# A change to a kernel

A Trainium2 kernel in raw Bass. Each change is traced through the code before it is run; then its result is given, and at the end why.

## The reference

~~~python
import numpy as np
import jax
import jax.numpy as jnp
def _softmax(x, axis=-1):
    return jax.nn.softmax(x, axis=axis)
def _gelu(x):
    return jax.nn.gelu(x, approximate=True)
def _silu(x):
    return jax.nn.silu(x)
def _sigmoid(x):
    return jax.nn.sigmoid(x)
def _layernorm(x, axis=-1, eps=1e-05):
    m = jnp.mean(x, axis=axis, keepdims=True)
    v = jnp.var(x, axis=axis, keepdims=True)
    return (x - m) / jnp.sqrt(v + eps)
def _scatter_add(tgt, idx, src, axis=0):
    return tgt.at[idx].add(src)
def _segment_sum(src, seg, n):
    return jax.ops.segment_sum(src, seg, n)
kernel_name = 'mk_sandwich_d1_jaxref_r4_043234'
def setup_inputs(seed: int=0):
    np.random.seed(seed)
    _w = jnp.asarray
    def _L0_attn_setup():
        import jax, jax.numpy as jnp
        import numpy as np
        D_MODEL = 256
        N_HEADS = 32
        HEAD_DIM = D_MODEL // N_HEADS
        EPS = 1e-05
        key = jax.random.key(seed)
        ks = jax.random.split(key, 6)
        B, S = (2, 512)
        scale = 1.0 / np.sqrt(D_MODEL)
        return {'x': jax.random.normal(ks[0], (B, S, D_MODEL), dtype=jnp.float32), 'Wqkv_w': jax.random.normal(ks[1], (3 * D_MODEL, D_MODEL), dtype=jnp.float32) * scale, 'Wqkv_b': jax.random.normal(ks[2], (3 * D_MODEL,), dtype=jnp.float32) * 0.01, 'gn_w': jnp.ones((D_MODEL,), dtype=jnp.float32), 'gn_b': jnp.zeros((D_MODEL,), dtype=jnp.float32), 'out_w': jax.random.normal(ks[3], (D_MODEL, D_MODEL), dtype=jnp.float32) * scale, 'out_b': jax.random.normal(ks[4], (D_MODEL,), dtype=jnp.float32) * 0.01}
    _L0_attn_in = _L0_attn_setup()
    def _L0_ffn_setup():
        import jax, jax.numpy as jnp
        import numpy as np
        TOP_K = 2
        def _ffn(x, gw, uw, dw):
            return jax.nn.silu(x @ gw.T) * (x @ uw.T) @ dw.T
        key = jax.random.key(seed)
        ks = jax.random.split(key, 8)
        w = lambda k, shape: jax.random.normal(k, shape, jnp.float32) * 0.02
        return dict(x=jax.random.normal(ks[0], (4, 512, 256), jnp.float32), gate_w=w(ks[1], (8, 256)), expert_gate=w(ks[2], (8, 704, 256)), expert_up=w(ks[3], (8, 704, 256)), expert_down=w(ks[4], (8, 256, 704)), shared_gate=w(ks[5], (704, 256)), shared_up=w(ks[6], (704, 256)), shared_down=w(ks[7], (256, 704)))
    _L0_ffn_in = _L0_ffn_setup()
    _d = {'L0_attn_x': _L0_attn_in['x'], 'L0_attn_Wqkv_w': _L0_attn_in['Wqkv_w'], 'L0_attn_Wqkv_b': _L0_attn_in['Wqkv_b'], 'L0_attn_gn_w': _L0_attn_in['gn_w'], 'L0_attn_gn_b': _L0_attn_in['gn_b'], 'L0_attn_out_w': _L0_attn_in['out_w'], 'L0_attn_out_b': _L0_attn_in['out_b'], 'L0_ffn_gate_w': _L0_ffn_in['gate_w'], 'L0_ffn_expert_gate': _L0_ffn_in['expert_gate'], 'L0_ffn_expert_up': _L0_ffn_in['expert_up'], 'L0_ffn_expert_down': _L0_ffn_in['expert_down'], 'L0_ffn_shared_gate': _L0_ffn_in['shared_gate'], 'L0_ffn_shared_up': _L0_ffn_in['shared_up'], 'L0_ffn_shared_down': _L0_ffn_in['shared_down']}
    _x0 = _d['L0_attn_x']
    _d['L0_attn_x'] = jax.random.normal(jax.random.fold_in(jax.random.key(seed), 1), (8, 512, 256), dtype=_x0.dtype)
    del _x0
    return _d
def reference(L0_attn_x, L0_attn_Wqkv_w, L0_attn_Wqkv_b, L0_attn_gn_w, L0_attn_gn_b, L0_attn_out_w, L0_attn_out_b, L0_ffn_gate_w, L0_ffn_expert_gate, L0_ffn_expert_up, L0_ffn_expert_down, L0_ffn_shared_gate, L0_ffn_shared_up, L0_ffn_shared_down):
    def _L0_attn_ref(x, Wqkv_w, Wqkv_b, gn_w, gn_b, out_w, out_b):
        import jax, jax.numpy as jnp
        import numpy as np
        D_MODEL = 256
        N_HEADS = 32
        HEAD_DIM = D_MODEL // N_HEADS
        EPS = 1e-05
        B, S, Dm = x.shape
        H, Dh = (N_HEADS, HEAD_DIM)
        qkv = x @ Wqkv_w.T + Wqkv_b
        qkv = qkv.reshape(B, S, 3, H, Dh)
        q, k, v = (qkv[:, :, 0], qkv[:, :, 1], qkv[:, :, 2])
        a = jnp.einsum('bthd,bshd->bhts', q, k)
        ctx = jnp.einsum('bhts,bshd->bthd', a, v)
        g = ctx.transpose(0, 2, 3, 1)
        mean = g.mean(axis=(2, 3), keepdims=True)
        var = ((g - mean) ** 2).mean(axis=(2, 3), keepdims=True)
        gh = (g - mean) * jax.lax.rsqrt(var + EPS)
        gh = gh * gn_w.reshape(H, Dh, 1) + gn_b.reshape(H, Dh, 1)
        ctx = gh.transpose(0, 3, 1, 2).reshape(B, S, Dm)
        return ctx @ out_w.T + out_b
    def _L0_ffn_ref(x, gate_w, expert_gate, expert_up, expert_down, shared_gate, shared_up, shared_down):
        import jax, jax.numpy as jnp
        import numpy as np
        TOP_K = 2
        def _ffn(x, gw, uw, dw):
            return jax.nn.silu(x @ gw.T) * (x @ uw.T) @ dw.T
        B, S, H = x.shape
        xf = x.reshape(-1, H)
        T = xf.shape[0]
        E = expert_gate.shape[0]
        shared = _ffn(xf, shared_gate, shared_up, shared_down)
        logits = xf @ gate_w.T
        probs = jax.nn.softmax(logits, axis=-1)
        topw, topi = jax.lax.top_k(probs, TOP_K)
        topw = topw / (topw.sum(-1, keepdims=True) + 1e-20)
        comb = jnp.zeros((T, E), xf.dtype).at[jnp.arange(T)[:, None], topi].add(topw)
        def body(acc, ws):
            gw, uw, dw, wcol = ws
            return (acc + _ffn(xf, gw, uw, dw) * wcol[:, None], None)
        routed, _ = jax.lax.scan(body, jnp.zeros_like(xf), (expert_gate, expert_up, expert_down, comb.T))
        return (shared + routed).reshape(B, S, H)
    x = L0_attn_x
    x = x + _layernorm(_L0_attn_ref(_layernorm(x, axis=-1), L0_attn_Wqkv_w, L0_attn_Wqkv_b, L0_attn_gn_w, L0_attn_gn_b, L0_attn_out_w, L0_attn_out_b), axis=-1)
    x = x + _layernorm(_L0_ffn_ref(_layernorm(x, axis=-1), L0_ffn_gate_w, L0_ffn_expert_gate, L0_ffn_expert_up, L0_ffn_expert_down, L0_ffn_shared_gate, L0_ffn_shared_up, L0_ffn_shared_down), axis=-1)
    return x
_drawn_inputs = setup_inputs
def setup_inputs(seed=0):
    import zlib
    import numpy as np
    out = dict(_drawn_inputs(seed))
    spreads = {'L0_attn_gn_w': (1.0, 0.2), 'L0_attn_gn_b': (0.0, 0.1)}
    factors = {}
    for name, (base, spread) in spreads.items():
        noise = np.random.default_rng([zlib.crc32(name.encode()), seed]).standard_normal(out[name].shape)
        drawn = base * np.exp(spread * noise) if base else spread * noise
        out[name] = jnp.asarray(drawn.astype(out[name].dtype))
    for name, factor in factors.items():
        out[name] = (out[name] * factor).astype(out[name].dtype)
    return out
~~~

## The kernel

This version passes the check below. Parts that the changes do not touch are left out, as marked.

~~~python
from contextlib import ExitStack
import concourse.bass as bass
from concourse import mybir
F32 = mybir.dt.float32
F16 = mybir.dt.float16
I32 = mybir.dt.int32
ALU = mybir.AluOpType
ACT = mybir.ActivationFunctionType
AX = mybir.AxisListType
P = 128
B, S, D = 8, 512, 256
HD = 8
TOK = B * S
NT = S // P
KD = D // P
E = 8
F = 704
FC = 6
GU = 2 * F
GJ = GU // P
TW = 256
TT = TW // P
NTILE = 2 * TOK // TW + E - 1
NCOL = NTILE * TT
NTB = TOK // P
EPS = 1e-5
X_SCALE = 2.0 ** 11
# ... lines 28 to 45 stand in the diff
    second = USES_SECOND if not isinstance(b, int) or b >= 0 else []
    return sorted(first + second)
def build(nc, x_in, Wqkv, bqkv, gn_w, gn_b, Wout, bout, gate_w, eg, eu, ed, sg, su, sd, out):
    xf = x_in.rearrange("b s d -> (b s) d")
    of = out.rearrange("b s d -> (b s) d")
    with ExitStack() as ctx:
        def sb(name, cols, dt=F32, parts=P):
            return ctx.enter_context(nc.sbuf_tensor(name, [parts, cols], dt))
        def sem(name):
            return ctx.enter_context(nc.semaphore(name))
        xn2_d = nc.dram_tensor("xn2_d", (TOK, D), F32, kind="Internal").ap()
        x2_d = nc.dram_tensor("x2_d", (TOK, D), F32, kind="Internal").ap()
        acc_d = nc.dram_tensor("acc_d", (TOK + P, D), F32, kind="Internal").ap()
        wgu = sb("wgu", NSLOT * SLOT_GU, F16)
        wdn = sb("wdn", NSLOT * SLOT_DN, F16)
        att = sb("att", 5120)
        xres = att[:, 0:1024].rearrange("p (t d) -> p t d", t=NT)
        xn = att[:, 1024:2048].rearrange("p (t d) -> p t d", t=NT)
        kv = att[:, 1024:3072].rearrange("p (t c) -> p t c", t=NT)
        orow = att[:, 2048:3072].rearrange("p (t d) -> p t d", t=NT)
        xT = att[:, 3072:4096].rearrange("p (k s) -> p k s", k=KD)
        qT = att[:, 4096:5120].rearrange("p (k s) -> p k s", k=KD)
        xhl = sb("xhl", 2 * KD * S, F16)
        xhl_v = xhl[:, :].rearrange("p (h k s) -> p h k s", h=2, k=KD)
        attw = sb("attw", 2816)
        wqkvT = attw[:, 0:1536].rearrange("p (k c) -> p k c", k=KD)
        woT = attw[:, 1536:2048].rearrange("p (k c) -> p k c", k=KD)
        kvb = attw[:, 2048:2560]
# ... lines 74 to 85 left out
        state = sb("state", KD * P)
        logits = sb("logits", NTB * E)
# ... lines 88 to 91 left out
        st6a, mva, vea, rstda = (sb(f"{name}", 4 * NT * w) for name, w in (("st6", 6), ("mv", 2), ("ve", 1), ("rstd", 1)))
        st6, mv, ve, rstd = ([arr[:, NT * w * n:NT * w * (n + 1)] for n in range(4)] for arr, w in ((st6a, 6), (mva, 2), (vea, 1), (rstda, 1)))
# ... lines 94 to 101 stand in the diff
        posi = sb("posi", 2 * NTB, I32)
        wts = sb("wts", 2 * NTB)
# ... lines 104 to 108 left out
        stg_gu = wgu[:, E * SLOT_GU:].bitcast(F32).rearrange("p (j d) -> p j d", j=GJ)
        stg_dn = wdn[:, E * SLOT_DN:].bitcast(F32).rearrange("p (t f) -> p t f", t=KD)
        last_gu = att[:, 0:2816].rearrange("p (j d) -> p j d", j=GJ)
        last_dn = att[:, 2816:4352].rearrange("p (t f) -> p t f", t=KD)
# ... lines 113 to 120 left out
        cmb_shift = [small[:, 16 + NT * r:16 + NT * (r + 1)] for r in range(4)]
        lo_col = gst[:, 0:4]
        wslot = upper[:, 0:NCOL]
        idx_s = ones[:, 0:NCOL].bitcast(I32)
        xg = attw[:, 0:1024].rearrange("p (r t d) -> p r t d", r=2, t=TT)
# ... lines 126 to 132 stand in the diff
        wait_passed = sem("wait_passed")
        setup_loaded = sem("setup_loaded")
# ... lines 135 to 139 left out
        x2_made = sem("x2_made")
        xn2_made = sem("xn2_made")
        x2_stored = sem("x2_stored")
# ... lines 143 to 147 left out
        att_done = sem("att_done")
# ... lines 149 to 158 left out
        kv_made = sem("kv_made")
# ... lines 160 to 168 left out
        max_made = sem("max_made")
# ... lines 170 to 174 left out
        gu_done = sem("gu_done")
# ... lines 176 to 179 left out
        dn_done = sem("dn_done")
# ... lines 181 to 199 left out
        idxs_made = sem("idxs_made")
# ... lines 201 to 214 stand in the diff
        def slot_gu(slot, h, k, j, n=1):
            return wgu[:, bass.ds(slot * SLOT_GU + ((h * KD + k) * GJ + j) * P, n * P)]
# ... lines 217 to 220 left out
        def passed(eng):
            eng.sem_inc(wait_passed, 1)
# ... lines 223 to 229 stand in the diff
            return att_ps[n % 2]
        def bank_ready(pe, b, n):
            here = [m for m in uses(b) if m < n and m % 2 == n % 2]
            if not here and isinstance(b, int) and b < 0:
                return
            rnd, m = (b, here[-1]) if here else (b - 1, [m for m in uses(b - 1) if m % 2 == n % 2][-1])
            s, per, count = READ[m]
            pe.wait_ge(s, (rnd + 1 if m in USES_FIRST else rnd) * per + count)
        def use_done(eng, b, n):
            before = 0 if isinstance(b, int) and b < 0 else len(USES_FIRST) + b * (len(USES_FIRST) + len(USES_SECOND))
# ... lines 240 to 246 stand in the diff
        def xg_ps(r):
# ... lines 248 to 252 left out
        def _(sp):
# ... lines 254 to 256 left out
            sp.dma_start(att[0:2, 2304:2432], bqkv[0:D].rearrange("(k p) -> k p", p=P)).then_inc(wqkv_staged, 16)
            sp.dma_start(att[0:2, 2432:2560], gn_w.rearrange("(k p) -> k p", p=P)).then_inc(wqkv_staged, 16)
            sp.dma_start(att[0:2, 2560:2688], gn_b.rearrange("(k p) -> k p", p=P)).then_inc(wqkv_staged, 16)
            sp.dma_start(kvb, bqkv[D:3 * D].rearrange("(o n) -> o n", o=1).to_broadcast([P, 2 * D])).then_inc(setup_loaded, 16)
            sp.dma_start(outb, bout.rearrange("(o n) -> o n", o=1).to_broadcast([P, D])).then_inc(setup_loaded, 16)
            def load_stage(g_src, u_src, d_src, gu, dn):
                n5 = 5 * P
                sp.dma_start(gu[:, 0:5, :], g_src[0:n5].rearrange("(j p) d -> p j d", p=P)).then_inc(stage_loaded, 16)
                sp.dma_start(gu[:, 5:10, :], u_src[0:n5].rearrange("(j p) d -> p j d", p=P)).then_inc(stage_loaded, 16)
                sp.dma_start(gu[0:64, 10, :], g_src[n5:F]).then_inc(stage_loaded, 16)
                sp.dma_start(gu[64:P, 10, :], u_src[n5:F]).then_inc(stage_loaded, 16)
                sp.dma_start(dn[:, :, 0:F], d_src.rearrange("(t p) f -> p t f", p=P)).then_inc(stage_loaded, 16)
                sp.dma_start(dn[:, :, F:F + 64], d_src[:, n5:F].rearrange("(t p) f -> p t f", p=P)).then_inc(stage_loaded, 16)
# ... lines 270 to 272 left out
            def load_x(b):
                sp.dma_start(xn, xf[bass.ds(b * S, S), :].rearrange("(t p) d -> p t d", p=P)).then_inc(x_loaded, 16)
# ... lines 275 to 277 left out
            def batch(b):
                if not isinstance(b, int) or b > 0:
# ... lines 280 to 289 stand in the diff
                    if not isinstance(b, int) or b < B - 2:
                        use_done(sp, b, STATE)
# ... lines 292 to 299 left out
            sp.dma_start(acc_d[TOK:TOK + P, :], xf[0:P, :]).then_inc(setup_loaded, 16)
# ... lines 301 to 310 left out
            sp.wait_ge(x2_stored, B * 16)
# ... lines 312 to 314 left out
            sp.wait_ge(prep_lo, B * NG)
# ... lines 316 to 343 stand in the diff
            g.memset(ident[:, :], 0.0).then_inc(link_p, 1)
# ... lines 345 to 366 left out
            def root(n, b, cols):
# ... lines 368 to 381 stand in the diff
                    if step[0] == "lno_stats":
                        root(LNO, b, NT)
# ... lines 384 to 391 left out
            def remainders(j, h, first):
                if not first:
                    pool.wait_ge(onehot_lo_made, j - 1)
                g.tensor_copy(lo_col[:, 2 * h:2 * h + 2], lof.rearrange("p (m j) -> p m j", m=2)[:, :, bass.ds(j, 1)]).then_inc(lo_col_made, 1)
# ... lines 396 to 445 left out
        def _(act):
# ... lines 447 to 450 left out
            for n in range(8):
                act.wait_ge(setup_turned, n + 1)
                src = att_bank(n)
# ... lines 454 to 471 left out
            def hidden_hi(t, c):
                q = t * FC + c
                act.wait_ge(h_made, q + 3)
                act.wait_ge(dn_done, q + 1)
# ... lines 476 to 482 left out
            def y_out(t, u, slot, routed=None):
                act.wait_ge(dn_done, FC + (t + 1) * FC)
# ... lines 485 to 490 left out
                for tt in range(TT):
                    by = scale_of(slot, 2) if routed is None else yw[:, tt:tt + 1]
                    ins = a.activation(ysb[:, tt * D:(tt + 1) * D], y_bank(u, tt), ACT.Copy, scale=by)
# ... lines 494 to 506 stand in the diff
                act.wait_ge(prep_turned, s * NG + n + 1)
                act.wait_ge(scale_made, s + 1)
                passed(act)
                src = prep_ps[n % 2]
                if what == "gu":
                    a.activation(slot_gu(s, 0, k, j, w), src[:, 0:w * P], ACT.Copy, scale=pw[:, 4:5]).then_inc(prep_hi, 1)
                else:
                    dst = wdn[:, bass.ds(s * SLOT_DN + j * 2 * D, 4 * D)].rearrange("p (c h d) -> p c h d", c=2, h=2)[:, :, 0, :]
                    a.activation(dst, src[:, :].rearrange("p (c d) -> p c d", c=2), ACT.Copy, scale=pw[:, 5:6]).then_inc(prep_hi, 1)
# ... lines 516 to 531 stand in the diff
                    if kind == "prep":
                        prep(b, step[1])
                    if kind == "lno_apply":
# ... lines 535 to 550 stand in the diff
            batch(0)
            with act.Fori(1, B - 1) as b:
# ... lines 553 to 559 stand in the diff
                if step[0] == "route_probs":
# ... lines 561 to 600 left out
            def deviation(g, r):
                act.wait_ge(cmb_ve, GB * g + r + 1)
# ... lines 603 to 617 stand in the diff
            pe.sem_inc(dn_done, FC)
            pe.wait_ge(const_made, 6)
            pe.wait_ge(wqkv_staged, 96)
            for n in range(8):
                wait(pe, setup_copied, n - 1)
                dst = att_bank(n)
                if n < 6:
                    k, j = n // 3, 2 * (n % 3)
                    for jj in range(2):
                        src = att[:, (j + jj) * D + k * P:(j + jj) * D + (k + 1) * P]
                        ins = te.transpose(dst[:, jj * P:(jj + 1) * P], src, ident[:, :])
                elif n == 6:
                    for k in range(KD):
                        for j in range(2):
                            src = att[:, 1536 + j * D + k * P:1536 + j * D + (k + 1) * P]
# ... lines 633 to 640 left out
            def gate_up(t, c, slot, x, x_sem, x_count):
# ... lines 642 to 653 left out
                ins.then_inc(gu_done, 1)
            def down(t, u, c, slot, tiles_out=2):
# ... lines 656 to 667 left out
                ins.then_inc(dn_done, 1)
            def ffn_step(kind, n, t0, b):
                t, c = t0 + n // FC, n % FC
# ... lines 671 to 677 stand in the diff
                if n == 0:
# ... lines 679 to 689 left out
            def turn(b, n, rows, made, count):
                pe.wait_ge(made, count)
                for k in range(KD):
                    bank_ready(pe, b, n + k)
                    for t in range(NT):
                        ins = te.transpose(att_bank(n + k)[:, t * P:(t + 1) * P], rows[:, t, k * P:(k + 1) * P], ident[:, :])
                    ins.then_inc(att_done, 1)
# ... lines 697 to 703 stand in the diff
                    if kind == "q":
                        pe.wait_ge(xT1a_made, b + 2)
                        pe.wait_ge(xT1b_made, b + 2)
                        for m in range(KD):
                            bank_ready(pe, b, QU + m)
                            for k in range(KD):
# ... lines 710 to 720 stand in the diff
                        for m in range(KD):
                            for t in range(NT):
                                ins = te.matmul(att_bank(STATE)[:, m * P:(m + 1) * P], kv[:, t, m * P:(m + 1) * P],
                                                kv[:, t, D + m * P:D + (m + 1) * P], start=(t == 0), stop=(t == NT - 1))
                        ins.then_inc(att_done, 1)
                    if kind == "ctx":
                        pe.wait_ge(state_made, b + 1)
                        pe.wait_ge(q_made, KD * (b + 1))
                        for m in range(KD):
                            bank_ready(pe, b, CTX + m)
                            te.matmul(att_bank(CTX + m)[:, :], state[:, m * P:(m + 1) * P], qT[:, m, :], start=True, stop=True).then_inc(att_done, 1)
                    if kind == "group_mean":
                        pe.wait_ge(gstat_made, 2 * b + 1)
                        bank_ready(pe, b, GMEAN)
                        te.matmul(att_bank(GMEAN)[:, 0:4], mask[:, :], gst[:, 0:4], start=True, stop=True).then_inc(att_done, 1)
                    if kind == "group_var":
                        pe.wait_ge(gstat_made, 2 * b + 2)
                        bank_ready(pe, b, GVAR)
                        te.matmul(att_bank(GVAR)[:, 0:2], mask[:, :], gst[:, 8:10], start=True, stop=True).then_inc(att_done, 1)
                    if kind == "out":
                        pe.wait_ge(ctxn_made, KD * (b + 1))
                        for h in range(2):
# ... lines 743 to 747 left out
                            ins.then_inc(att_done, 1)
# ... lines 749 to 752 left out
                    if kind == "logits":
# ... lines 754 to 760 left out
                        ins.then_inc(att_done, 1)
            batch(-1)
            batch(0)
            with pe.Fori(1, B - 1) as b:
                batch(b)
# ... lines 766 to 772 stand in the diff
                if kind == "route_slots":
# ... lines 774 to 776 left out
                    te.matmul(att_ps[0][:, 256:512], ones[:, :], r_m, start=True, stop=True).then_inc(counted, 1)
# ... lines 778 to 802 left out
            def routed(i, r, slot, before, turn=True, later=None):
                t = 2 * B + i
                def gu(c):
# ... lines 806 to 848 left out
        def _(dve):
            v = nc.vector
            dve.sem_inc(h_made, 2)
            dve.sem_inc(lo_made, 2)
# ... lines 853 to 859 stand in the diff
                links[0] += 1
# ... lines 861 to 863 left out
            def stats(src, b, n, base):
# ... lines 865 to 871 left out
                v.tensor_scalar(ve[n][:, :], mv[n].rearrange("p (t s) -> p t s", s=2)[:, :, 1], EPS, None, ALU.add).then_inc(ve_made[n], 1)
# ... lines 873 to 884 left out
            def hidden_lo(t, c):
# ... lines 886 to 890 left out
                if c < FC - 1:
                    v.tensor_tensor(lo, h, hi, ALU.subtract).then_inc(lo_made, 1)
# ... lines 893 to 913 stand in the diff
                v.tensor_scalar(scale_of(s, 0), pw[:, 2:3], 2.0 ** -14 / X_SCALE, None, ALU.mult)
                v.tensor_scalar(scale_of(s, 1), pw[:, 0:1], 2.0 ** -17 / X_SCALE, None, ALU.mult)
                l2(v.scalar_tensor_tensor(out=pw[:, 6:7], in0=pw[:, 2:3], scalar=pw[:, 2:3], in1=pw[:, 3:4], op0=ALU.mult, op1=ALU.mult))
                v.tensor_scalar(scale_of(s, 2), pw[:, 6:7], 2.0 ** -11, None, ALU.mult).then_inc(scale_made, 1)
            def prep(s, n):
# ... lines 919 to 927 left out
            def batch(b):
                links[0] = 0
                base = link_base(b)
# ... lines 931 to 937 stand in the diff
                        stats(xn, b, LN1, base)
# ... lines 939 to 958 stand in the diff
                        prep(b, step[1])
# ... lines 960 to 968 left out
                    if kind == "group_mean":
                        use_done(dve, b, GMEAN)
                        v.tensor_scalar(gst[:, 4:8], att_bank(GMEAN)[:, 0:4], 1.0 / HD, None, ALU.mult).then_inc(gmean_made, 1)
# ... lines 972 to 974 left out
                    if kind == "group_var":
                        use_done(dve, b, GVAR)
                        v.scalar_tensor_tensor(out=gst[:, 12:14], in0=att_bank(GVAR)[:, 0:2], scalar=1.0 / HD, in1=g3[:, 1, :, 1],
                                               op0=ALU.mult, op1=ALU.add).then_inc(gvar_made, 1)
                        dve.wait_ge(gvar_made, b + 1)
                        v.tensor_scalar(ve[GN][:, 0:KD], gst[:, 12:14], EPS, None, ALU.add).then_inc(ve_made[GN], 1)
                    if kind == "ctx_norm":
                        dve.wait_ge(rstd_made[GN], b + 1)
                        linked(v.tensor_tensor(gst[:, 12:14], rstd[GN][:, 0:KD], colv[:, 2:4], ALU.mult), base)
                        linked(v.tensor_tensor(gst[:, 14:16], g3[:, 1, :, 0], gst[:, 12:14], ALU.mult), base)
# ... lines 985 to 991 stand in the diff
                                ins = v.tensor_tensor(orow[:, t, :], att_bank(OUT + h)[:, (t % 2) * D:(t % 2 + 1) * D], outb, ALU.add)
# ... lines 993 to 1000 left out
                    if kind == "x2":
                        dve.wait_ge(o_scaled, NT * (b + 1))
                        dve.wait_ge(xres_loaded, 16 * (b + 1))
                        v.tensor_tensor(att[:, 0:1024], att[:, 0:1024], att[:, 2048:3072], ALU.add).then_inc(x2_made, 1)
                        dve.wait_ge(x2_made, b + 1)
                        stats(xres, b, LN2, base)
                    if kind == "ln2_apply":
# ... lines 1008 to 1016 stand in the diff
                            v.scalar_tensor_tensor(out=xhl_v[:, 1, k, :], in0=xT[:, k, :], scalar=X_SCALE, in1=xhl_v[:, 0, k, :],
# ... lines 1018 to 1043 left out
                rl(v.tensor_tensor(te8(dst), rev_b, by_tile(mr), ALU.is_equal))
            links[0] = 0
# ... lines 1046 to 1055 stand in the diff
                    prep(B, step[1])
                if kind == "route_probs":
                    dve.wait_ge(logits_made, B)
                    rl(v.tensor_reduce(ms, te8(logits[:, :]), AX.X, ALU.max))
                    v.tensor_tensor(te8(r_t), te8(logits[:, :]), by_tile(ms), ALU.subtract).then_inc(diff_made, 1)
# ... lines 1061 to 1066 left out
                if kind == "route_top2":
# ... lines 1068 to 1070 left out
                    v.tensor_tensor(r_m, r_o1, r_o2, ALU.add).then_inc(m_made, 1)
# ... lines 1072 to 1134 left out
            def routed(i, r, slot, before, turn=True):
                t = 2 * B + i
                def gu(c):
# ... lines 1138 to 1154 left out
                v.tensor_scalar(yw[:, 0:TT], wslot[:, bass.ds(i * TT, TT)], scale_of(slot, 2), None, ALU.mult).then_inc(yw_made, 1)
# ... lines 1156 to 1166 left out
            routed(NTILE - 1, 0, s2, True, turn=False)
            hidden_lo(2 * B + NTILE - 1, 5)
# ... lines 1169 to 1177 stand in the diff
                for t in range(NT):
                    ins = v.bn_aggr(mv[r][:, 2 * t:2 * t + 2], st6[r][:, 6 * t:6 * t + 6])
                ins.then_inc(cmb_link, 1)
                dve.wait_ge(cmb_link, n * CL + 2)
                v.tensor_scalar(ve[r][:, :], mv[r].rearrange("p (t s) -> p t s", s=2)[:, :, 1], EPS, None, ALU.add).then_inc(cmb_ve, 1)
# ... lines 1183 to 1187 left out
                v.scalar_tensor_tensor(out=cmb_shift[r], in0=mv[r].rearrange("p (t s) -> p t s", s=2)[:, :, 0], scalar=-1.0, in1=rstd[r][:, :],
                                       op0=ALU.mult, op1=ALU.mult).then_inc(cmb_nmr, 1)
# ... lines 1190 to 1196 stand in the diff
                    if r > 0:
# ... lines 1198 to 1217 left out
~~~

## The check

Each version is built for the chip and then run in the instruction-level simulator with its race detector on. The run must end, and the outputs must be finite and agree with the reference within bounds. A version can fail by a data race, a semaphore race, a deadlock, NaN or inf, wrong values, a read of memory that it has not written, or a refusal by the build. The simulator fills memory that was never written with NaN and refuses most reads of bytes that still belong to an earlier tile.

## Change 1, to the kernel above

~~~diff
--- before.py
+++ after.py
@@ -28,18 +28,23 @@
 SLOT_GU = 2 * KD * GU
 SLOT_DN = FC * 2 * D
 NSLOT = E + 1
-ORDER = [("ln1_stats",), ("ctx",), ("G", 0), ("ln1_apply",), ("channel_stats",), ("G", 1), ("group_mean",), ("turn1",), ("G", 2), ("D", 0),
-         ("group_var",), ("G", 3), ("D", 1), ("ctx_norm",), ("G", 4), ("D", 2), ("out",), ("prep_max",), ("G", 5), ("D", 3), ("lno_stats",), ("q",),
-         ("G", 6), ("D", 4), ("lno_apply",), ("prep_scale",), ("prep", 0), ("G", 7), ("D", 5), ("x2",), ("kv",), ("prep", 1), ("G", 8), ("D", 6),
-         ("prep", 2), ("prep", 3), ("ln2_apply",), ("state",), ("G", 9), ("D", 7), ("prep", 4), ("prep", 5), ("turn2",), ("G", 10), ("D", 8),
-         ("prep", 6), ("prep", 7), ("logits",), ("G", 11), ("D", 9), ("prep", 8), ("D", 10), ("D", 11)]
-FIRST_HALF = ("ln1_stats", "ln1_apply", "turn1", "q", "kv", "state")
-TAIL = [("G", 0), ("route_probs",), ("G", 1), ("route_top1",), ("G", 2), ("D", 0), ("G", 3), ("D", 1), ("route_top2",), ("G", 4), ("D", 2),
-        ("G", 5), ("D", 3), ("route_slots",), ("G", 6), ("D", 4), ("route_positions",), ("G", 7), ("D", 5), ("route_invert",), ("prep_max",), ("G", 8), ("D", 6),
-        ("prep_scale",), ("prep", 0), ("prep", 1), ("G", 9), ("D", 7), ("prep", 2), ("prep", 3), ("G", 10), ("D", 8), ("prep", 4),
-        ("prep", 5), ("G", 11), ("D", 9), ("prep", 6), ("prep", 7), ("prep", 8), ("D", 10), ("D", 11)]
-CTX, GMEAN, TURN1, GVAR, OUT, QU, KVU, STATE, TURN2, LOGIT = 0, 2, 3, 5, 6, 8, 10, 14, 15, 17
-USES_FIRST = [TURN1, TURN1 + 1, QU, QU + 1, KVU, KVU + 1, KVU + 2, KVU + 3, STATE]
+ORDER = [("ln1_stats",), ("G", 0), ("H", 0), ("ctx",), ("ctx_out",), ("G", 1), ("channel_stats",), ("H", 1), ("group_mean",), ("G", 2), ("group_var",),
+         ("D", 0), ("H", 2), ("G", 3), ("D", 1), ("ctx_norm",), ("H", 3), ("out",), ("ln1_apply",), ("out_out",), ("G", 4), ("D", 2), ("H", 4),
+         ("lno_stats",), ("turn1",), ("turn1_out",), ("G", 5), ("D", 3), ("H", 5), ("prep_max", 0), ("q",), ("lno_apply",), ("q_out",),
+         ("G", 6), ("D", 4), ("H", 6), ("x2",), ("prep_max", 1), ("kv", 0), ("kv_out", 0), ("G", 7), ("D", 5), ("H", 7), ("prep_max", 2), ("kv", 1), ("kv_out", 1),
+         ("G", 8), ("D", 6), ("H", 8), ("ln2_apply",), ("prep_max", 3), ("kv", 2), ("kv_out", 2), ("turn2",), ("kv", 3), ("kv_out", 3), ("prep_scale",),
+         ("turn2_out",), ("G", 9), ("D", 7), ("H", 9), ("prep", 0), ("logits",), ("logits_out",), ("state",), ("state_out",), ("prep", 1), ("prep", 2),
+         ("G", 10), ("D", 8), ("H", 10), ("prep", 3), ("prep", 4), ("G", 11), ("D", 9), ("H", 11), ("prep", 5), ("xhl",), ("prep", 6), ("D", 10), ("prep", 7),
+         ("D", 11), ("prep", 8)]
+FIRST_HALF = ("ln1_stats", "ln1_apply", "turn1", "turn1_out", "q", "q_out", "kv", "kv_out", "state", "state_out")
+TAIL = [("G", 0), ("route_probs",), ("H", 0), ("G", 1), ("route_top1",), ("H", 1), ("G", 2), ("D", 0), ("H", 2), ("G", 3), ("D", 1), ("route_top2",), ("H", 3),
+        ("G", 4), ("D", 2), ("H", 4), ("G", 5), ("D", 3), ("route_slots",), ("H", 5), ("G", 6), ("D", 4), ("route_positions",), ("H", 6),
+        ("G", 7), ("D", 5), ("route_invert",), ("H", 7), ("prep_max", 0), ("prep_max", 1), ("prep_max", 2), ("prep_max", 3), ("G", 8), ("D", 6), ("H", 8),
+        ("prep_scale",), ("prep", 0), ("prep", 1), ("G", 9), ("D", 7), ("H", 9), ("prep", 2), ("prep", 3), ("G", 10), ("D", 8), ("H", 10), ("prep", 4),
+        ("prep", 5), ("G", 11), ("D", 9), ("H", 11), ("prep", 6), ("prep", 7), ("prep", 8), ("D", 10), ("D", 11)]
+CTX, GMEAN, GVAR, OUT, TURN1, QU, TURN2, LOGIT, STATE = 0, 2, 3, 4, 6, 8, 13, 16, 17
+KV_USES = [10, 11, 12, 15]
+USES_FIRST = [TURN1, TURN1 + 1, QU, QU + 1] + KV_USES + [STATE]
 USES_SECOND = [CTX, CTX + 1, GMEAN, GVAR, OUT, OUT + 1, TURN2, TURN2 + 1, LOGIT]
 def uses(b):
     first = USES_FIRST if not isinstance(b, int) or b < B - 1 else []
@@ -94,8 +99,8 @@
         nmr = sb("nmr", NT)
         mhalf = sb("mhalf", NT)
         gst = sb("gst", 16)
-        mx = sb("mx", 2)
-        mxa = sb("mxa", 2)
+        mx = sb("mx", 4)
+        mxa = sb("mxa", 4)
         pw = sb("pw", 8)
         small = sb("small", 176)
         tokf = sb("tokf", NTB)
@@ -126,7 +131,10 @@
         xt16 = att[:, 0:1024].bitcast(F16).rearrange("p (r h k s) -> p r h k s", r=2, h=2, k=KD)
         GB = 4
         NGRP = B // GB
-        cmb = wgu[:, 0:GB * 4096].bitcast(F32).rearrange("p (r a t d) -> p r a t d", r=GB, a=2, t=NT)
+        y_rows = wgu[:, 0:B * 2048].bitcast(F32).rearrange("p (n t d) -> p n t d", n=B, t=NT)
+        x2_rows = wdn[:, 0:B * 2048].bitcast(F32).rearrange("p (n t d) -> p n t d", n=B, t=NT)
+        def rows_of(arr, g, r):
+            return arr[:, bass.ds(GB * g + r, 1)].rearrange("p n t d -> p (n t) d")
         ps = [ctx.enter_context(nc.psum_tensor(f"ps{i}", [P, 512], F32)) for i in range(8)]
         gu_ps, y_ps, att_ps, prep_ps = ps[0:2], ps[2:4], ps[4:6], ps[6:8]
         const_made = sem("const_made")
@@ -201,14 +209,15 @@
         yw_made = sem("yw_made")
         scattered = sem("scattered")
         y_added = sem("y_added")
-        cmb_loaded = [sem(f"cmb_loaded{r}") for r in range(4)]
+        x2_loaded = [sem(f"x2_loaded{r}") for r in range(4)]
+        acc_loaded = [sem(f"acc_loaded{r}") for r in range(4)]
         cmb_link = sem("cmb_link")
         cmb_ve = sem("cmb_ve")
         cmb_sd = sem("cmb_sd")
         cmb_nmr = sem("cmb_nmr")
         cmb_norm = sem("cmb_norm")
         out_made = sem("out_made")
-        out_stored = [sem(f"out_stored{r}") for r in range(4)]
+        out_stored = sem("out_stored")
         def wait(eng, s, value):
             if not (isinstance(value, int) and value <= 0):
                 eng.wait_ge(s, value)
@@ -223,7 +232,7 @@
         READ = {LOGIT: (logits_made, 1, 1), STATE: (state_made, 1, 1), GMEAN: (gmean_made, 1, 1), GVAR: (gvar_made, 1, 1)}
         for k, (s1, s2) in enumerate(((xT1a_made, xT2a_made), (xT1b_made, xT2b_made))):
             READ |= {TURN1 + k: (s1, 1, 1), TURN2 + k: (s2, 1, 1), QU + k: (q_made, KD, k + 1), CTX + k: (ctx_made, KD, k + 1), OUT + k: (o_made, 2, k + 1)}
-        READ |= {KVU + t: (kv_made, NT, t + 1) for t in range(NT)}
+        READ |= {KV_USES[t]: (kv_made, NT, t + 1) for t in range(NT)}
         def y_bank(u, tt):
             return (y_ps, att_ps)[u][tt][:, 0:D]
         def att_bank(n):
@@ -240,7 +249,7 @@
             eng.wait_ge(att_done, before + uses(b).index(n) + 1)
         def steps(b):
             for step in ORDER:
-                first, shared = step[0] in FIRST_HALF, step[0] in ("G", "D")
+                first, shared = step[0] in FIRST_HALF, step[0] in ("G", "D", "H")
                 if isinstance(b, int) and (b < 0 and not first or b == 0 and shared or b == B - 1 and first):
                     continue
                 yield step
@@ -280,10 +289,10 @@
                     sp.wait_ge(xn2_stored, b * 16)
                     use_done(sp, b - 1, TURN2 + 1)
                 sp.dma_start(xres, xf[bass.ds(b * S, S), :].rearrange("(t p) d -> p t d", p=P)).then_inc(xres_loaded, 16)
+                sp.wait_ge(x2_made, b + 1)
+                sp.dma_start(x2_d[bass.ds(b * S, S), :].rearrange("(t p) d -> p t d", p=P), xres).then_inc(x2_stored, 16)
                 if not isinstance(b, int) or b > 0:
                     store_shared(2 * b - 2)
-                sp.wait_ge(x2_made, b + 1)
-                sp.dma_start(x2_d[bass.ds(b * S, S), :].rearrange("(t p) d -> p t d", p=P), xres).then_inc(x2_stored, 16)
                 sp.wait_ge(xn2_made, b + 1)
                 sp.dma_start(xn2_d[bass.ds(b * S, S), :].rearrange("(t p) d -> p t d", p=P), xres).then_inc(xn2_stored, 16)
                 if not isinstance(b, int) or b < B - 1:
@@ -316,28 +325,19 @@
             load_expert(E - 1, last_gu, last_dn)
             for u in range(2):
                 store_shared(2 * B - 2 + u)
-            def load_rows(a, src, g, r):
-                sp.dma_start(cmb[:, r, a], src[bass.ds((GB * g + r) * S, S), :].rearrange("(t p) d -> p t d", p=P)).then_inc(cmb_loaded[r], 16)
-            def store_out(g, r):
-                sp.wait_ge(out_made, GB * g + r + 1)
-                sp.dma_start(of[bass.ds((GB * g + r) * S, S), :].rearrange("(t p) d -> p t d", p=P), cmb[:, r, 1]).then_inc(out_stored[r], 16)
-            sp.wait_ge(gu_done, FC * (2 * B + NTILE))
-            for r in range(GB):
-                load_rows(1, x2_d, 0, r)
+            def load_rows(arr, src, loaded):
+                for n in range(B):
+                    if n >= GB:
+                        sp.wait_ge(loaded[n - GB], 16)
+                    sp.dma_start(arr[:, n], src[n * S:(n + 1) * S, :].rearrange("(t p) d -> p t d", p=P)).then_inc(loaded[n % GB], 16)
+            sp.wait_ge(dn_done, FC * (2 * B + NTILE + 1))
+            load_rows(x2_rows, x2_d, x2_loaded)
             sp.wait_ge(scattered, 16 * TT * NTILE)
-            for r in range(GB):
-                load_rows(0, acc_d, 0, r)
-            with sp.Fori(0, NGRP - 1) as g:
-                for r in range(GB):
-                    store_out(g, r)
-                    load_rows(0, acc_d, g + 1, r)
-                for r in range(GB):
-                    sp.wait_ge(out_stored[r], 16 * (g + 1))
-                    load_rows(1, x2_d, g + 1, r)
-            for r in range(GB):
-                store_out(NGRP - 1, r)
-            for r in range(GB):
-                sp.wait_ge(out_stored[r], 16 * NGRP)
+            load_rows(y_rows, acc_d, acc_loaded)
+            with sp.Fori(0, B) as n:
+                sp.wait_ge(out_made, n + 1)
+                sp.dma_start(of[bass.ds(n * S, S), :].rearrange("(t p) d -> p t d", p=P), rows_of(x2_rows, 0, n)).then_inc(out_stored, 16)
+            sp.wait_ge(out_stored, 16 * B)
         @block.gpsimd
         def _(pool):
             g = nc.gpsimd
@@ -368,14 +368,14 @@
                 pool.wait_ge(ve_made[n], b + 1)
                 g.tensor_tensor(rstd[n][:, 0:cols], ve[n][:, 0:cols], mhalf[:, 0:cols], ALU.pow).then_inc(rstd_made[n], 1)
             def prep_scale(s):
-                pool.wait_ge(max_made, s + 1)
+                pool.wait_ge(max_made, 4 * s + 4)
                 passed(pool)
                 g.partition_all_reduce(mxa[:, :], mx[:, :], P, bass.bass_isa.ReduceOp.max).then_inc(maxall_made, 1)
             def batch(b):
                 for step in steps(b):
                     if step[0] == "ln1_stats":
                         root(LN1, b + 1, NT)
-                    if step[0] == "prep_max":
+                    if step[0] == "prep_scale":
                         prep_scale(b)
                     if step[0] == "ctx_norm":
                         root(GN, b, KD)
@@ -494,13 +494,13 @@
                     ins.then_inc(y_made, 1)
             def ffn_step(kind, n, t0, slot):
                 t, c = t0 + n // FC, n % FC
-                if kind == "G":
+                if kind == "H":
                     gate_up(t, c, slot)
                     if n > 0:
                         hidden_hi(t0 + (n - 1) // FC, (n - 1) % FC)
                     if n == 2 * FC - 1:
                         hidden_hi(t, c)
-                elif c == FC - 1:
+                elif kind == "D" and c == FC - 1:
                     y_out(t, 0, slot)
             def prep(s, n):
                 what, k, j, w = GROUPS[n]
@@ -516,16 +516,16 @@
             def batch(b):
                 for step in steps(b):
                     kind = step[0]
-                    if kind in "GD":
+                    if kind in "GDH":
                         ffn_step(kind, step[1], 2 * b - 2, 0)
-                    if kind == "turn1":
+                    if kind == "turn1_out":
                         use_done(act, b, TURN1)
                         a.copy(xT[:, 0, :], att_bank(TURN1)[:, :]).then_inc(xT1a_made, 1)
-                    if kind == "q":
+                    if kind == "q_out":
                         for m in range(KD):
                             use_done(act, b, QU + m)
                             a.activation(qT[:, m, :], att_bank(QU + m)[:, :], ACT.Identity, bias=colv[:, m:m + 1]).then_inc(q_made, 1)
-                    if kind == "ctx":
+                    if kind == "ctx_out":
                         for m in range(KD):
                             use_done(act, b, CTX + m)
                             a.copy(qT[:, m, :], att_bank(CTX + m)[:, :]).then_inc(ctx_made, 1)
@@ -535,16 +535,17 @@
                         act.wait_ge(nmr_made, b + 1)
                         for t in range(NT):
                             a.activation(orow[:, t, :], orow[:, t, :], ACT.Identity, bias=nmr[:, t:t + 1], scale=rstd[LNO][:, t:t + 1]).then_inc(o_scaled, 1)
-                    if kind == "turn2":
+                    if kind == "turn2_out":
                         use_done(act, b, TURN2)
                         a.copy(xT[:, 0, :], att_bank(TURN2)[:, :]).then_inc(xT2a_made, 1)
+                    if kind == "xhl":
                         act.wait_ge(xT2a_made, b + 1)
                         act.wait_ge(xT2b_made, b + 1)
                         for k in range(KD):
                             if k == 0:
                                 wait(act, gu_done, 2 * FC * b)
                             a.activation(xhl_v[:, 0, k, :], xT[:, k, :], ACT.Copy, scale=X_SCALE).then_inc(hi_x_made, 1)
-                    if kind == "logits":
+                    if kind == "logits_out":
                         use_done(act, b, LOGIT)
                         a.copy(logits[:, bass.ds(b * NT * E, NT * E)], att_bank(LOGIT)[:, 0:NT * E]).then_inc(logits_made, 1)
             batch(-1)
@@ -553,7 +554,7 @@
                 batch(b)
             batch(B - 1)
             for step in TAIL:
-                if step[0] in "GD":
+                if step[0] in "GDH":
                     ffn_step(step[0], step[1], 2 * B - 2, 0)
                 if step[0] == "prep":
                     prep(B, step[1])
@@ -603,15 +604,15 @@
                 a.activation(cmb_dev[r], ve[r][:, :], ACT.Sqrt).then_inc(cmb_sd, 1)
             def scaling(g, r):
                 act.wait_ge(cmb_nmr, GB * g + r + 1)
+                passed(act)
+                rows = rows_of(y_rows, g, r)
                 for t in range(NT):
-                    a.activation(cmb[:, r, 0, t, :], cmb[:, r, 0, t, :], ACT.Identity, bias=cmb_shift[r][:, t:t + 1],
+                    a.activation(rows[:, t, :], rows[:, t, :], ACT.Identity, bias=cmb_shift[r][:, t:t + 1],
                                  scale=rstd[r][:, t:t + 1]).then_inc(cmb_norm, 1)
             with act.Fori(0, NGRP) as g:
-                deviation(g, 0)
-                for r in range(1, GB):
+                for r in range(GB):
                     deviation(g, r)
-                    scaling(g, r - 1)
-                scaling(g, GB - 1)
+                    scaling(g, r)
         @block.tensor
         def _(pe):
             te = nc.tensor
@@ -671,7 +672,7 @@
                 if kind == "G":
                     u = n // FC
                     gate_up(t, c, 0, lambda h, k: xhl_v[:, h, k, u * TW:(u + 1) * TW], xhl_made, b * KD)
-                else:
+                elif kind == "D":
                     down(t, 0, c, 0)
             def prep(s, n, gu, dn):
                 what, k, j, w = GROUPS[n]
@@ -697,7 +698,7 @@
             def batch(b):
                 for step in steps(b):
                     kind = step[0]
-                    if kind in "GD":
+                    if kind in "GDH":
                         ffn_step(kind, step[1], 2 * b - 2, b)
                     if kind == "turn1":
                         turn(b, TURN1, xn, xn_made, b + 2)
@@ -710,11 +711,11 @@
                                 ins = te.matmul(att_bank(QU + m)[:, :], wqkvT[:, k, m * P:(m + 1) * P], xT[:, k, :], start=(k == 0), stop=(k == KD - 1))
                             ins.then_inc(att_done, 1)
                     if kind == "kv":
-                        for t in range(NT):
-                            bank_ready(pe, b, KVU + t)
-                            for k in range(KD):
-                                ins = te.matmul(att_bank(KVU + t)[:, :], xT[:, k, t * P:(t + 1) * P], wqkvT[:, k, D:3 * D], start=(k == 0), stop=(k == KD - 1))
-                            ins.then_inc(att_done, 1)
+                        t = step[1]
+                        bank_ready(pe, b, KV_USES[t])
+                        for k in range(KD):
+                            ins = te.matmul(att_bank(KV_USES[t])[:, :], xT[:, k, t * P:(t + 1) * P], wqkvT[:, k, D:3 * D], start=(k == 0), stop=(k == KD - 1))
+                        ins.then_inc(att_done, 1)
                     if kind == "state":
                         pe.wait_ge(kv_made, NT * (b + 2))
                         bank_ready(pe, b, STATE)
@@ -766,7 +767,7 @@
             batch(B - 1)
             for step in TAIL:
                 kind = step[0]
-                if kind in "GD":
+                if kind in "GDH":
                     ffn_step(kind, step[1], 2 * B - 2, B)
                 if kind == "prep":
                     prep(B, step[1], last_gu, last_dn)
@@ -853,7 +854,7 @@
             dve.wait_ge(setup_copied, 8)
             dve.wait_ge(setup_loaded, 48)
             dve.wait_ge(const_made, 6)
-            L_FIRST, L_SECOND, L_PREP = 2, 9, 4
+            L_FIRST, L_SECOND, L_PREP = 2, 9, 5
             links = [0]
             def linked(ins, base):
                 ins.then_inc(link_v, 1)
@@ -893,21 +894,22 @@
                 else:
                     v.tensor_tensor(hi[64:P], h[64:P], hi[64:P], ALU.subtract).then_inc(lo_made, 1)
             def ffn_step(kind, n, t0, slot):
-                if kind == "G":
+                if kind == "H":
                     gate_up(t0 + n // FC, n % FC, slot)
                     if n > 0:
                         hidden_lo(t0 + (n - 1) // FC, (n - 1) % FC)
                     if n == 2 * FC - 1:
                         hidden_lo(t0 + n // FC, n % FC)
-            def prep_max(s, gu, dn):
+            def prep_max(s, n, gu, dn):
                 dve.wait_ge(stage_loaded, 96 * (s + 1))
-                v.tensor_reduce(mx[:, 0:1], gu, AX.XY, ALU.max, apply_absolute_value=True)
-                v.tensor_reduce(mx[:, 1:2], dn, AX.XY, ALU.max, apply_absolute_value=True).then_inc(max_made, 1)
+                part = gu[:, 4 * n:min(4 * n + 4, GJ), :] if n < 3 else dn
+                v.tensor_reduce(mx[:, n:n + 1], part, AX.XY, ALU.max, apply_absolute_value=True).then_inc(max_made, 1)
             def prep_scale(s, base):
                 dve.wait_ge(maxall_made, s + 1)
                 def l2(ins):
                     linked(ins, base)
-                l2(v.tensor_scalar(pw[:, 0:2], mxa[:, :], 2.0 ** -30, None, ALU.max))
+                l2(v.tensor_reduce(mxa[:, 0:1], mxa[:, 0:3], AX.X, ALU.max))
+                l2(v.tensor_scalar(pw[:, 0:2], mxa[:, 0:4:3], 2.0 ** -30, None, ALU.max))
                 l2(v.tensor_scalar(pw[:, 2:4].bitcast(I32), pw[:, 0:2].bitcast(I32), 0x7F800000, None, ALU.bitwise_and))
                 l2(v.reciprocal(pw[:, 0:2], pw[:, 2:4]))
                 v.tensor_scalar(pw[:, 4:6], pw[:, 0:2], 2.0 ** 14, None, ALU.mult)
@@ -931,7 +933,7 @@
                 g3 = gst[:, 0:8].rearrange("p (w m s) -> p w m s", w=2, s=2)
                 for step in steps(b):
                     kind = step[0]
-                    if kind in "GD":
+                    if kind in "GDH":
                         ffn_step(kind, step[1], 2 * b - 2, 0)
                     if kind == "ln1_stats":
                         dve.wait_ge(x_loaded, 16 * (b + 2))
@@ -939,20 +941,20 @@
                     if kind == "ln1_apply":
                         dve.wait_ge(rstd_made[LN1], b + 2)
                         normalise(xn, LN1).then_inc(xn_made, 1)
-                    if kind == "turn1":
+                    if kind == "turn1_out":
                         use_done(dve, b, TURN1 + 1)
                         v.tensor_copy(xT[:, 1, :], att_bank(TURN1 + 1)[:, :]).then_inc(xT1b_made, 1)
-                    if kind == "kv":
-                        for t in range(NT):
-                            use_done(dve, b, KVU + t)
-                            v.tensor_tensor(kv[:, t, :], att_bank(KVU + t)[:, :], kvb, ALU.add).then_inc(kv_made, 1)
-                    if kind == "state":
+                    if kind == "kv_out":
+                        t = step[1]
+                        use_done(dve, b, KV_USES[t])
+                        v.tensor_tensor(kv[:, t, :], att_bank(KV_USES[t])[:, :], kvb, ALU.add).then_inc(kv_made, 1)
+                    if kind == "state_out":
                         use_done(dve, b, STATE)
                         for m in range(KD):
                             ins = v.tensor_tensor(state[:, m * P:(m + 1) * P], att_bank(STATE)[:, m * P:(m + 1) * P], mask[:, :], ALU.mult)
                         ins.then_inc(state_made, 1)
                     if kind == "prep_max":
-                        prep_max(b, stg_gu, stg_dn)
+                        prep_max(b, step[1], stg_gu, stg_dn)
                     if kind == "prep_scale":
                         prep_scale(b, base)
                     if kind == "prep":
@@ -985,7 +987,7 @@
                         linked(v.tensor_tensor(gst[:, 10:12], colv[:, 4:6], gst[:, 14:16], ALU.subtract), base)
                         for m in range(KD):
                             v.tensor_scalar(qT[:, m, :], qT[:, m, :], gst[:, 12 + m:13 + m], gst[:, 10 + m:11 + m], ALU.mult, ALU.add).then_inc(ctxn_made, 1)
-                    if kind == "out":
+                    if kind == "out_out":
                         for h in range(2):
                             use_done(dve, b, OUT + h)
                             for t in (2 * h, 2 * h + 1):
@@ -1008,9 +1010,10 @@
                         dve.wait_ge(rstd_made[LN2], b + 1)
                         dve.wait_ge(x2_stored, 16 * (b + 1))
                         normalise(xres, LN2).then_inc(xn2_made, 1)
-                    if kind == "turn2":
+                    if kind == "turn2_out":
                         use_done(dve, b, TURN2 + 1)
                         v.tensor_copy(xT[:, 1, :], att_bank(TURN2 + 1)[:, :]).then_inc(xT2b_made, 1)
+                    if kind == "xhl":
                         dve.wait_ge(xT2b_made, b + 1)
                         for k in range(KD):
                             dve.wait_ge(hi_x_made, KD * b + k + 1)
@@ -1046,10 +1049,10 @@
             tail_base = link_base(B - 1) + L_SECOND + L_PREP
             for step in TAIL:
                 kind = step[0]
-                if kind in "GD":
+                if kind in "GDH":
                     ffn_step(kind, step[1], 2 * B - 2, 0)
                 if kind == "prep_max":
-                    prep_max(B, last_gu, last_dn)
+                    prep_max(B, step[1], last_gu, last_dn)
                 if kind == "prep_scale":
                     prep_scale(B, tail_base)
                 if kind == "prep":
@@ -1169,9 +1172,11 @@
             CL = 3
             def group_stats(g, r):
                 n = GB * g + r
-                dve.wait_ge(cmb_loaded[r], 32 * (g + 1))
+                dve.wait_ge(acc_loaded[r], 16 * (g + 1))
+                passed(dve)
+                rows = rows_of(y_rows, g, r)
                 for t in range(NT):
-                    ins = v.bn_stats(st6[r][:, 6 * t:6 * t + 6], cmb[:, r, 0, t, :])
+                    ins = v.bn_stats(st6[r][:, 6 * t:6 * t + 6], rows[:, t, :])
                 ins.then_inc(cmb_link, 1)
                 dve.wait_ge(cmb_link, n * CL + 1)
                 passed(dve)
@@ -1190,7 +1195,9 @@
             def group_sum(g, r):
                 n = GB * g + r
                 dve.wait_ge(cmb_norm, NT * (n + 1))
-                v.tensor_tensor(cmb[:, r, 1], cmb[:, r, 1], cmb[:, r, 0], ALU.add).then_inc(out_made, 1)
+                dve.wait_ge(x2_loaded[r], 16 * (g + 1))
+                passed(dve)
+                v.tensor_tensor(rows_of(x2_rows, g, r), rows_of(x2_rows, g, r), rows_of(y_rows, g, r), ALU.add).then_inc(out_made, 1)
             with dve.Fori(0, NGRP) as g:
                 for r in range(GB):
                     group_stats(g, r)
~~~

### Trace

1. Hunks in order.
- Constants: ORDER and TAIL are re-cut. "H" steps are new, `_out` steps split evacuation from matmul, `prep_max` comes in four parts, and the PSUM use numbers change, with `KV_USES = [10, 11, 12, 15]`.
- `mx`, `mxa`: 2 to 4 columns.
- `cmb` becomes `y_rows` on `wgu` and `x2_rows` on `wdn`. Semaphores `x2_loaded`, `acc_loaded` and a single `out_stored`.
- `READ` keys kv through `KV_USES`; `steps` counts "H" as shared.
- SP: x2 store before `store_shared`; new final loads and stores.
- Pool: waits `max_made` at 4s+4, at step `prep_scale`.
- ACT: work moved to H, `turn1_out`, `q_out`, `ctx_out`, `turn2_out`, `xhl`, `logits_out`; combine loop reordered.
- PE: kv is one tile per step; D is explicit.
- DVE: matching splits, `L_PREP` 5, a reduce over `mxa`, combine on the new views.

2. Do the use numbers match PE order? Middle batch: ctx 0,1; group_mean 2; group_var 3; out 4,5; turn1 6,7; q 8,9; kv 0,1,2 at 10,11,12; turn2 13,14; kv 3 at 15; logits 16; state 17. The constants agree, so `att_done` counts name the right uses. Batch -1 gives 6..12, 15, 17, which are nine increments, equal to `len(USES_FIRST)`. Batch B-1 keeps only the second list, in the same relative order. Closed.

3. Bank waits. Parity picks `att_ps[n % 2]`. Batch -1: use 15 finds 11 and waits `kv_made` >= 2; use 17 finds 15 and waits `kv_made` >= 4. Batch 0: use 0 falls back to use 12 of batch -1 (`kv_made` >= 3), and use 1 to 17 (`state_made` >= 1). Use 13 waits 11 (`kv_made` 4(b+1)+2); use 14 waits 12 (4(b+1)+3). Use 15 has odd predecessors 1,3,5,7,9,11,13, so it waits READ[13], `xT2a_made` >= b+1. Each bank is evacuated before reuse, so no PSUM conflict.

4. What does that last wait imply for SBUF? `xT2a_made` comes from ACT at `turn2_out`: `a.copy(xT[:, 0, :], att_bank(TURN2)[:, :]).then_inc(xT2a_made, 1)`. Its target is `xT[:, 0, :]`, the same bytes as `turn1_out`'s `a.copy(xT[:, 0, :], att_bank(TURN1)[:, :])`. PE's kv 3 then runs `te.matmul(att_bank(KV_USES[t])[:, :], xT[:, k, t * P:(t + 1) * P], wqkvT[:, k, D:3 * D], ...)` with t = 3, k = 0 and 1. It needs the transposed `xn` of batch b+1, put there by turn1.

Trip b = 0: `turn1_out` fills `xT` with batch 1's normalised input. q and kv 0..2 read it. PE transposes for turn2, and ACT overwrites `xT[:, 0, :]` with batch 0's second layernorm, transposed. Only then does `xT2a_made` reach 1, and only then may kv 3 start. Its k = 0 half is therefore batch 0's second-norm data. For k = 1, DVE reaches `turn2_out` after `kv_out` 3, which waits for kv 3, so that half is still batch 1's. The product mixes two tensors.

Trips b = 1..6 repeat this for batches 2..7. Batch -1 has no turn2, so batch 0's kv is right.

5. Is it a reported race instead? ACT's write waits `att_done` through use 13. PE raises this after kv 2, and the Trainium skill (TensorE page) says matmuls start and complete in program order, so the kv 0..2 reads precede it. kv 3's read follows `xT2a_made`, incremented at the copy's completion. Both sides are ordered, so the wrong read is deterministic and race-free.

6. Can it deadlock? kv 3 waits ACT `turn2_out`; ACT needs turn2 use 13, already issued, and its earlier steps (H 8 and before) depend on DVE steps ahead of `kv_out` 3. DVE `kv_out` 3 waits kv 3, then `turn2_out` takes use 14, and PE's logits wait `xT2b_made`. No cycle.

7. FFN split. D 0 needs hidden 0, made in H 1, which stands before D 0. D 10 and D 11 follow H 11. G n needs the read of gate/up n-2 in H n-2, which stands earlier each time. `xhl` waits `gu_done` 12b, reached after G 11 of batch b. No cycle found.

8. Other aliases in `att`. `kv_out` 0,1 cover columns 1024..2047 (`xn`), read by turn1 before. `kv_out` 2,3 cover 2048..3071 (`orow`), last read by `x2`, earlier on DVE and closed by the `x2_made` wait. `qT`: ctx, ctx_norm, out, then `q_out` behind PE's q use. `xT` after `xhl`: ACT's next `turn1_out` waits PE turn1, which waits `xn_made` from a DVE step after `xhl`; DVE's own write is behind its `hi_x_made` waits. Closed.

9. prep_max. Four `max_made` per s match 4s+4. Parts 0..2 cover j 0..3, 4..7, 8..10, and part 3 is `dn`. `mxa[:, 0:4:3]` selects columns 0 and 3. `l2` calls are now five, matching `L_PREP` 5. The all-reduce takes four written columns.

10. Combine. `y_rows` and `x2_rows` need 16384 F16 columns each; `wgu` has 9*5632 = 50688 and `wdn` 9*3072 = 27648. The x2 loads wait `dn_done` for every down step, the initial FC included. The acc loads wait every scatter. Load n >= 4 waits 16 on `loaded[n-4]` before a second DMA shares the semaphore, so counts cannot mix. DVE waits 16(g+1) on both. The single `out_stored` is read only at its full total. ACT's scaling r waits `cmb_nmr`; DVE's remaining lines there are left out.

11. SP order. `store_shared` now follows the `x2_made` wait. ACT reaches D 5's y_out before `lno_apply`, and its buffer is freed by an earlier store; the y_out wait lines are left out, and the printed lines show no cycle.

12. Size of the damage. For batches 1..7, tokens 384..511 get K and V with half their contraction taken from another tensor. These rows are a quarter of the sum in the `state` matmul, hence in every context row of the batch. The group norm and the later layernorm rescale the attention result to unit size before it is added to x, so the error is not shrunk. All quantities stay finite. The forecast is wrong values, certain on every schedule: kv 3 cannot start until `xT[:, 0, :]` has been overwritten.

Verdict before the run: it gives wrong values (chance of passing: 3 in 100).

### Result

The version gave wrong values.

~~~text
output 0 (8, 512, 256): relative error 3.096e-01 (under 2e-2 is asked for); farthest at (3, 201, 142): 1.4009044170379639 for 5.020023345947266
~~~

## Trying a fix

Step 4 found it: kv 3 follows turn2, so it multiplies an overwritten `xT[:, 0, :]`. The message's 3.096e-01, farthest at (3, 201, 142), lies in batch 3, one of step 4's damaged batches. Repair: issue kv 3 before turn2 and renumber uses to match; `KV_USES` becomes 10 to 13, `TURN2` 14.

~~~diff
--- before.py
+++ after.py
@@ -33,5 +33,5 @@
          ("lno_stats",), ("turn1",), ("turn1_out",), ("G", 5), ("D", 3), ("H", 5), ("prep_max", 0), ("q",), ("lno_apply",), ("q_out",),
          ("G", 6), ("D", 4), ("H", 6), ("x2",), ("prep_max", 1), ("kv", 0), ("kv_out", 0), ("G", 7), ("D", 5), ("H", 7), ("prep_max", 2), ("kv", 1), ("kv_out", 1),
-         ("G", 8), ("D", 6), ("H", 8), ("ln2_apply",), ("prep_max", 3), ("kv", 2), ("kv_out", 2), ("turn2",), ("kv", 3), ("kv_out", 3), ("prep_scale",),
+         ("G", 8), ("D", 6), ("H", 8), ("ln2_apply",), ("prep_max", 3), ("kv", 2), ("kv_out", 2), ("kv", 3), ("turn2",), ("kv_out", 3), ("prep_scale",),
          ("turn2_out",), ("G", 9), ("D", 7), ("H", 9), ("prep", 0), ("logits",), ("logits_out",), ("state",), ("state_out",), ("prep", 1), ("prep", 2),
          ("G", 10), ("D", 8), ("H", 10), ("prep", 3), ("prep", 4), ("G", 11), ("D", 9), ("H", 11), ("prep", 5), ("xhl",), ("prep", 6), ("D", 10), ("prep", 7),
@@ -43,6 +43,6 @@
         ("prep_scale",), ("prep", 0), ("prep", 1), ("G", 9), ("D", 7), ("H", 9), ("prep", 2), ("prep", 3), ("G", 10), ("D", 8), ("H", 10), ("prep", 4),
         ("prep", 5), ("G", 11), ("D", 9), ("H", 11), ("prep", 6), ("prep", 7), ("prep", 8), ("D", 10), ("D", 11)]
-CTX, GMEAN, GVAR, OUT, TURN1, QU, TURN2, LOGIT, STATE = 0, 2, 3, 4, 6, 8, 13, 16, 17
-KV_USES = [10, 11, 12, 15]
+CTX, GMEAN, GVAR, OUT, TURN1, QU, TURN2, LOGIT, STATE = 0, 2, 3, 4, 6, 8, 14, 16, 17
+KV_USES = [10, 11, 12, 13]
 USES_FIRST = [TURN1, TURN1 + 1, QU, QU + 1] + KV_USES + [STATE]
 USES_SECOND = [CTX, CTX + 1, GMEAN, GVAR, OUT, OUT + 1, TURN2, TURN2 + 1, LOGIT]
~~~

ACT's overwrite now waits `att_done` through use 14, after kv 3's reads; DVE's waits use 15. Use 13 waits kv 1's evacuation, 14 waits kv 2's, 15 waits kv 3's, and DVE does `kv_out` 3 before `turn2_out`, so no cycle appears. Batch -1 still has nine uses. The risk is another wrong value hidden behind the large error in left-out lines; the uses and aliases checked make a pass likely. Chance of passing: 91 in 100.

The patched version passed the check.

The run confirms the cause: with kv 3 ahead of turn2 the outputs agree; the patched version was not run on a chip. The patch cures the fault, since every read of the first-half `xT` now precedes both overwrites. It gives up turn2 running ahead of kv 3: use 15 now waits for `kv_out` 3. A second transposed buffer would be another place to mend. The other hunks were run only together.

## Why change 1 failed

The deciding rule comes from the code: an `att_done` count covers the matmuls issued up to its use, so ACT's copy into `xT[:, 0, :]` waits for kv 3's reads only if kv 3 is issued before turn2. DVE's copy into `xT[:, 1, :]` waited for them in both versions, because it follows `kv_out` 3. Before the change, `ORDER` put `("kv",)` with all four tiles ahead of `("turn2",)`. On a chip the failing version's semaphores would force the same overwrite (not run).

The trace in hindsight. The forecast was right. Step 4 decided it, on the use-15 wait derived in step 3; steps 5 and 12 rightly made it race-free and finite.

Step 11 is false in "ACT reaches D 5's y_out before `lno_apply`": `ORDER` puts `("lno_apply",)` before `("G", 6)` and `("D", 5)` after `("G", 7)`, so `y_out` comes later. The conclusion of no cycle does not depend on it.

Steps 6 (logits waiting `xT2b_made`), 7 (the gate/up buffer reads), 10 and 11 rested partly on left-out lines. The patched version keeps the H split, `prep_max` parts, combine and SP order, which settles the doubts of steps 7, 10 and 11 for the simulator only. The failing run ended and gave outputs, which settles step 6's question of a cycle there.

To carry over. When a software-pipelined step list is re-cut, check for each split matmul that semaphores or engine order hold every later overwrite of its SBUF operand until its reads are done, and work out which evacuation its bank wait now names. The place in the list does not show this across engines: `turn2_out` stood after kv 3 in the failing `ORDER`, yet ACT's copy ran first.
